# A change to a kernel

A Trainium2 kernel in raw Bass. Each change is traced through the code before it is run; then its result is given, and at the end why.

## The inputs

From the reference program:

~~~python
kernel_name = 'mk_recurrent_d1_jaxref_r8_3cf0a1'
~~~

The reference program's inputs, by name, type and shape:

~~~text
L0_attn_x: float32 [8, 512, 128]
L0_attn_W_in: float32 [644, 128]
L0_attn_conv_w: float32 [256, 1, 4]
L0_attn_A_log: float32 [4]
L0_attn_dt_bias: float32 [4]
L0_attn_W_out: float32 [128, 256]
L0_ffn_centroids: float32 [64, 128]
L0_ffn_expert_biases: float32 [64]
L0_ffn_Ws_up: float32 [128, 64]
L0_ffn_Ws_down: float32 [64, 128]
L0_ffn_W_up: float32 [64, 128, 64]
L0_ffn_W_down: float32 [64, 64, 128]
~~~

## The kernel

This version passes the check below. Parts that the changes do not touch are left out, as marked.

~~~python
from contextlib import ExitStack
import concourse.bass as bass
from concourse import mybir
F32 = mybir.dt.float32
F32R = mybir.dt.float32r
ALU = mybir.AluOpType
ACT = mybir.ActivationFunctionType
AX_X = mybir.AxisListType.X
P = 128
LOWEST = -3.4028234e38
LN_EPS = 1e-5
RMS_EPS = 1.1920929e-07
# ... lines 13 to 17 left out
HALF_P = P // 2
BLOCKS = 4
BY_PE = 2
class Signal:
    def __init__(self, sem, per):
        self.sem, self.per = sem, per
    def start(self, eng):
        eng.sem_inc(self.sem, self.per)
    def wait(self, eng, b, k=None):
        k = self.per - 1 if k is None else k
        eng.wait_ge(self.sem, b * self.per + (self.per + k + 1))
# ... lines 29 to 35 stand in the diff
    H = 4
    DI = 2 * D
    HP = DI // H
    N = (w_proj.shape[1] - 2 * DI - H - E) // 3
    F = ws_up.shape[1] // 2
    NP = E // 2
    G = DI // P
# ... lines 43 to 48 left out
    with ctx:
        def sb(name, shape, dt=F32):
            return ctx.enter_context(nc.sbuf_tensor(name, shape, dt))
        def sem(name):
            return ctx.enter_context(nc.semaphore(name))
# ... lines 54 to 59 left out
        wp_hi, wp_lo = sb("wp_hi", [P, w_proj.shape[1]], F32R), sb("wp_lo", [P, w_proj.shape[1]], F32R)
# ... lines 61 to 64 left out
        ident = sb("ident", [P, P])
# ... lines 66 to 72 left out
        cwb = sb("cwb", [P, BLOCKS, 2, T])
        S = sb("S", [P, T])
        x_tok = sb("x_tok", [P, J, D])
        stats = sb("stats", [P, J, 6])
        mv = sb("mv", [P, J, 2])
        var_e = sb("var_e", [P, J])
        rstd = sb("rstd", [P, J])
        xh, xl = sb("xh", [P, 2, T], F32R), sb("xl", [P, 2, T], F32R)
        sz = sb("sz", [P, 2, J, DI])
        btd = sb("btd", [P, J, BTD])
        xraw = sb("xraw", [P, G, T + K - 1])
        xc = sb("xc", [P, G, T])
        bt, ct = sb("bt", [P, T]), sb("ct", [P, T])
# ... lines 86 to 94 left out
        cum = sb("cum", [P, 2 * J * H])
        grown = sb("grown", [P, 2, J, H])
        decay = sb("decay", [P, J, H, P])
# ... lines 98 to 109 left out
        c_pair = sb("c_pair", [P, T], F32R)
        s_pair, s_low = sb("s_pair", [P, J - 1, DI], F32R), sb("s_low", [P, J - 1, DI], F32R)
        prod = sb("prod", [P, DEPTH, T])
        shared = sb("shared", [P, T], F32R)
# ... lines 114 to 120 stand in the diff
        SCAN = [("conv", g) for g in range(G)] + [("bc", 0), ("cum", 0)] + [("between", j) for j in range(J)]
        SCAN += [("xct", 0), ("score", 0), ("xct", 1), ("score", 1)]
        for j in range(J):
            SCAN += [("y", j)]
            if j + 1 < J:
                SCAN += [("delta", j)]
            if j:
                SCAN += [("ygt", j - 1), ("outp", j - 1)]
# ... lines 129 to 141 stand in the diff
            return SLOT[fill[0]][fill[1]]
        assert SCAN == sorted(SCAN, key=slot_of) and ENTER == sorted(ENTER, key=slot_of)
        FILLS = sorted(SCAN + ENTER, key=slot_of)
        place = {f: n for n, f in enumerate(FILLS)}
        per = {}
        for name, _ in FILLS:
            per[name] = per.get(name, 0) + 1
        filled = {name: signal(f"{name}_in_psum", n) for name, n in per.items()}
        def bank_of(name, k=0):
# ... lines 151 to 156 stand in the diff
            part = ENTER if (name, k) in ENTER else SCAN
            n = place[name, k] - RING
            while alone and n >= 0 and FILLS[n] not in part:
                n -= RING
            if alone and n < 0 and part is ENTER:
                return
            turn = 0
            if n < 0:
                turn = -1
                n = max(m for m in range(len(FILLS)) if (m - place[name, k]) % RING == 0)
            before, i = FILLS[n]
            apart_by = turn + (FILLS[n] in ENTER) - ((name, k) in ENTER)
            assert apart_by >= -1
            if apart_by < 0:
                readers[before].wait_previous(pe, b, i)
            else:
                readers[before].wait(pe, b + apart_by if apart_by else b, i)
        rows_landed, conv_landed, w_out_landed = sem("rows_landed"), sem("conv_w_landed"), sem("w_out_landed")
        ws_up_landed, ws_down_landed, w_proj_landed = sem("ws_up_landed"), sem("ws_down_landed"), sem("w_proj_landed")
        s_piece = [sem(f"up_weights_{i}_landed") for i in range(4)]
        s_down = [sem(f"down_weights_{i}_landed") for i in range(2)]
# ... lines 178 to 183 stand in the diff
        s_shared_hi, s_shared_lo = sem("shared_down_high_made"), sem("shared_down_low_made")
        s_passed = sem("lone_waits_passed")
        x_landed = sem("x_landed")
        stats_ready = signal("stats_ready", 2 * J)
        var_ready, rstd_ready = signal("var_ready", 1), signal("rstd_ready", 1)
        xn_ready = signal("xn_ready", J)
        xh_ready, xl_ready = signal("xh_ready", 1), signal("xl_ready", 1)
        sz_ready, btd_ready = signal("silu_z_ready", J), signal("btd_ready", J)
        xraw_ready = signal("xraw_ready", G)
        bt_ready, ct_ready = signal("bt_ready", 1), signal("ct_ready", 1)
# ... lines 194 to 198 left out
        cum_kept = signal("cum_kept", 1)
# ... lines 200 to 206 left out
        cwb_landed = [sem(f"weights_of_block_{i}_landed") for i in range(BLOCKS)]
        smask_ready, mix_ready = signal("masked_scores_ready", J), signal("mix_ready", J)
        xdt_ready, xw_ready = signal("xdt_ready", J), signal("xw_ready", J)
        yint_ready, y_ready = signal("y_inter_ready", J), signal("y_ready", J)
        ss_ready, rs_ready = signal("y_square_sum_ready", J), signal("y_rstd_ready", 3 * J)
        yg_ready, ygt_ready = signal("gated_y_ready", J), signal("gated_y_t_ready", J)
# ... lines 213 to 219 stand in the diff
        u_filled, u_read = signal("up_in_psum", NQ), signal("hidden_ready", NQ)
        prod_ready = signal("weighted_hidden_ready", NQ)
        shared_high_ready = signal("shared_high_part_ready", 1)
        down_done = signal("down_product_done", NQ)
        gate_ready = signal("gate_t_ready", 1)
        fin_step, fin_read = signal("result_step_done", 2), signal("result_stored", 1)
        xres_landed = sem("x_residual_landed")
        stored = sem("result_landed_in_dram")
        block = ctx.enter_context(nc.Block())
        def at(tile, b):
            return tile[:, b % 2, :]
# ... lines 231 to 262 left out
        def first(b):
            return isinstance(b, int) and b == 0
        x_view = x.rearrange("b (j p) d -> b p j d", p=P)
        def dram_at(view, b):
            return view[bass.ds(b, 1), :, :, :].rearrange("a p j d -> (a p) j d")
        C_CONV, C_BC = TOK, TOK + DI
        WP = w_proj.shape[1]
# ... lines 270 to 274 left out
        def u_bank(b, p):
            return bank[U_BANK[(b + p) % len(U_BANK)]]
        def spread_bank(p):
            return bank[(Y_BANK, RING_BANK[place["between", 0] % RING])[p - 1]]
        def up_quarter(q):
            pairs = slice(q * QUARTER, (q + 1) * QUARTER)
            return (w_up[:, q * QUARTER * P:(q + 1) * QUARTER * P], up_hi[:, pairs, :].rearrange("p a t -> p (a t)"),
# ... lines 282 to 284 left out
        def split_low(eng, n):
            src, hi, lo = SPLITS[n]
            eng.wait_ge(s_split_hi, 2 + n + 1)
            eng.tensor_tensor(lo, land[n], hi.bitcast(F32), ALU.subtract).then_inc(s_split_lo, 1)
# ... lines 289 to 295 stand in the diff
                sp.dma_start(out[bass.ds(b, 1), :, :].rearrange("a d t -> (a d) t"), S[:, :]).then_inc(stored, 16)
# ... lines 297 to 303 stand in the diff
                for j in range(2):
                    sp.dma_start(kept[j], cws[j * E:(j + 1) * E, :, :]).then_inc(cw_stored.sem, 16)
                cw_stored.wait(sp, b)
            def spread_weights(b, blocks):
                for i in blocks:
                    if i >= BLOCKS:
                        prod_ready.wait(sp, b, 2 * (i - BLOCKS) + 2)
                    else:
                        prod_ready.wait_previous(sp, b, 2 * (i - BLOCKS) + 2 + NP)
                    kept = cw_rows[bass.ds(b % 2, 1), :, :].rearrange("a (h q) t -> (a h) q t", h=2)
                    pairs = kept[:, 2 * i:2 * i + 2, :].rearrange("h q t -> h (q t)")
                    sp.dma_start(cwb[:, i % BLOCKS, :, :].rearrange("p q t -> p (q t)"),
                                 pairs.unsqueeze(0).to_broadcast([F, 2, 2 * T])).then_inc(cwb_landed[i % BLOCKS], 16)
            def window(b, done, following, loading):
# ... lines 318 to 325 stand in the diff
                if following is not None:
                    store_weights(following)
                    spread_weights(following, range(BLOCKS))
            cw_stored.start(sp)
            load(0)
            sp.dma_start(land_proj, w_proj).then_inc(w_proj_landed, 16)
            def land_down(i):
                sp.dma_start(dn[:, i * HALF:(i + 1) * HALF, :].rearrange("p a t -> p (a t)"),
                             w_down[:, i * HALF * D:(i + 1) * HALF * D]).then_inc(s_down[i], 16)
            for n, (src, hi, lo) in enumerate(SPLITS):
                if n == 3:
                    land_down(0)
# ... lines 338 to 343 stand in the diff
            for b in range(NB):
                window(b, b - 1 if b else None, b + 1 if b + 1 < NB else None, b + 2 if b + 2 < NB else None)
            finish(NB - 1)
        @block.gpsimd
        def _(pool):
            for s in (var_ready, rstd_ready, xw_ready, mix_ready, yg_ready, rs_ready, stated_ready,
                      c_pair_ready, s_parts_ready, spread_ready):
                s.start(pool)
            pool.memset(ident[:, :], 0.0).then_inc(s_const, 1)
# ... lines 353 to 361 left out
            pool.affine_select(out=ident[:, :], in_=ident[:, :], compare_op=ALU.not_equal, fill=1.0, base=0,
# ... lines 363 to 366 left out
            for p in range(BY_PE):
                for j in range(2):
                    expert = j * E + p
                    pool.tensor_tensor(pick[:, p, j, :].rearrange("p (f h) -> p f h", h=2),
                                       ident[:, expert:expert + NP + 1:NP].unsqueeze(1).to_broadcast([P, F, 2]),
                                       ones[:, :].rearrange("p (f h) -> p f h", h=2), ALU.mult).then_inc(s_pick, 1)
            def enter(b):
                yield WHEN["stats"][0]
                stats_ready.wait(pool, b)
                apart(pool)
                pool.tensor_scalar(var_e[:, :], mv[:, :, 1], LN_EPS, None, ALU.add).then_inc(var_ready.sem, 1)
                var_ready.wait(pool, b)
                pool.tensor_tensor(rstd[:, :], var_e[:, :], minus_half[:, :], ALU.pow).then_inc(rstd_ready.sem, 1)
                for j in range(J):
                    yield WHEN["spread"][j]
                    da_step.wait(pool, b)
                    if first(b) and j == 0:
                        pool.wait_ge(s_halves, 1)
                    filled["between"].wait_previous(pool, b, j)
                    for part, mask, spread in ((da_pair, upper_pair[:, :], spread_pair), (da_hi, upper[:, HALF_P:], spread_hi),
                                               (da_lo, upper[:, HALF_P:], spread_lo)):
                        pool.tensor_tensor(spread[:, j, :, :], mask.unsqueeze(1).to_broadcast([P, H, HALF_P]),
                                           part[:, j, :].bitcast(F32).unsqueeze(2).to_broadcast([P, H, HALF_P]), ALU.mult)\
                            .then_inc(spread_ready.sem, 1)
            def scan(b):
                def chunk_inputs(j):
# ... lines 393 to 396 left out
                    pool.tensor_tensor(mix[:, q, :, :], decay[:, j, :, :],
                                       smask[:, q, :].unsqueeze(1).to_broadcast([P, H, P]), ALU.mult).then_inc(mix_ready.sem, 1)
                    xdt_ready.wait(pool, b, j)
                    pool.tensor_tensor(xw[:, q, :].rearrange("p (h n) -> p h n", h=H),
                                       xdt[:, q, :].rearrange("p (h n) -> p h n", h=H),
                                       decay[:, j, :, P - 1:P].to_broadcast([P, H, HP]), ALU.mult).then_inc(xw_ready.sem, 1)
                def decay_state(j):
                    grown_ready.wait(pool, b)
                    state_ready.wait(pool, b, j - 1)
                    pool.tensor_tensor(state_d[:, j - 1, :].rearrange("p (h n) -> p h n", h=H),
                                       state[0:N, j - 1, :].rearrange("p (h n) -> p h n", h=H),
                                       grown[0:N, 1, j, :].unsqueeze(2).to_broadcast([N, H, HP]), ALU.mult)\
                        .then_inc(stated_ready.sem, 1)
                def state_parts(j):
                    state_ready.wait(pool, b, j)
                    filled["y"].wait_previous(pool, b, j + 1)
                    for half_ in range(2):
                        pool.tensor_scalar(s_pair[half_ * N:(half_ + 1) * N, j, :], state[0:N, j, :], 1.0, None, ALU.mult)\
                            .then_inc(s_parts_ready.sem, 1)
                    s_parts_ready.wait(pool, b, 3 * j + 1)
                    pool.tensor_tensor(s_low[0:N, j, :], state[0:N, j, :], s_pair[0:N, j, :].bitcast(F32), ALU.subtract)\
                        .then_inc(s_parts_ready.sem, 1)
                yield WHEN["c_parts"][0]
                ct_ready.wait(pool, b)
                filled["y"].wait_previous(pool, b)
                pool.tensor_scalar(c_pair[0:N, :], ct[0:N, :], 1.0, None, ALU.mult).then_inc(c_pair_ready.sem, 1)
                c_pair_ready.wait(pool, b, 0)
                pool.tensor_tensor(c_pair[N:2 * N, :], ct[0:N, :], c_pair[0:N, :].bitcast(F32), ALU.subtract)\
# ... lines 425 to 428 left out
                for j in range(J):
# ... lines 430 to 433 left out
                    pool.tensor_tensor(yg[:, q, :], y[:, q, :], half(sz, b)[:, j, :], ALU.mult).then_inc(rs_ready.sem, 1)
# ... lines 435 to 439 left out
                    pool.tensor_scalar(sse[:, j:j + 1], ss[:, j:j + 1], 1.0 / DI, RMS_EPS, ALU.mult, ALU.add)\
# ... lines 441 to 444 left out
                    pool.tensor_scalar(yg[:, q, :], yg[:, q, :], rs[:, j:j + 1], None, ALU.mult).then_inc(yg_ready.sem, 1)
                    if j + 2 < J:
                        if j + 1 < J - 1:
                            decay_state(j + 1)
                        yield from chunk_inputs(j + 2)
                pool.sem_inc(stated_ready.sem, 2)
# ... lines 451 to 457 stand in the diff
                    if p == 3 and b:
                        add_residual(b - 1)
                    mixer.advance(p)
                mixer.advance(LAST)
            Mixer(enter(0)).advance(LAST)
            for b in range(NB - 1):
                experts(b, Mixer(merge(scan(b), enter(b + 1))))
            experts(NB - 1, Mixer(scan(NB - 1)))
        @block.scalar
        def _(act):
            for s in (xh_ready, sz_ready, btd_ready, xraw_ready, bt_ready, ct_ready, xc_ready, tap0_done, dt_exp,
# ... lines 469 to 471 left out
            act.dma_start(rows_sb[:, :], rows).then_inc(rows_landed, 16)
            act.dma_start(land_su, ws_up).then_inc(ws_up_landed, 16)
            act.dma_start(conv_sb[:, :, :], conv_w).then_inc(conv_landed, 16)
            act.dma_start(ws_land[:, :], ws_down).then_inc(ws_down_landed, 16)
            act.dma_start(w_out_sb[:, :, :], w_out_t).then_inc(w_out_landed, 16)
            act.wait_ge(w_proj_landed, 16)
            act.activation(wp_hi[:, :], land_proj, ACT.Copy).then_inc(s_split_hi, 1)
            def split_high(n, src, hi):
                act.wait_ge(s_piece[n], 16)
# ... lines 481 to 488 stand in the diff
                    act.activation(half(sz, b)[:, j, :], tok_bank(b, j)[:, 0:DI], ACT.Silu).then_inc(sz_ready.sem, 1)
                for j in range(J):
                    yield SLOT["tok"][j] + 1
                    filled["tok"].wait(act, b, j)
                    if not first(b):
                        gate_of(j)
                    route_step.wait_previous(act, b)
                    filled["delta"].wait_previous(act, b)
                    act.activation(btd[:, j, :], tok_bank(b, j)[:, DI:TOK], ACT.Copy).then_inc(btd_ready.sem, 1)
                yield WHEN["dt_exp"][0]
                dt_step.wait(act, b, 1)
                act.activation(dtu[:, :, :], dtv[:, :, :], ACT.Exp).then_inc(dt_exp.sem, 1)
                btd_ready.wait(act, b)
                route_step.wait_previous(act, b)
                act.activation(sig[:, :, :], btd[:, :, N + H:], ACT.Exp, scale=-1.0).then_inc(affexp_ready.sem, 1)
                yield SLOT["cwt"][0]
                if first(b):
                    for j in range(J):
                        gate_of(j)
                yield SLOT["cwt"][0] + 1
                filled["cwt"].wait(act, b)
                cw_stored.wait_previous(act, b)
                act.activation(cws[:, :, :].rearrange("p k t -> p (k t)"), cwt_bank(b)[:, 0:J // 2 * P], ACT.Copy)\
                    .then_inc(cw_kept.sem, 1)
            def scan(b):
                for g in range(G):
                    yield SLOT["conv"][g] + 1
                    filled["conv"].wait(act, b, g)
                    tap_done[g].wait_previous(act, b)
                    act.activation(xraw[:, g, K - 1:], bank_of("conv", g)[:, :], ACT.Copy).then_inc(xraw_ready.sem, 1)
                    xraw_ready.wait(act, b, g)
                    filled["xct"].wait_previous(act, b)
                    act.activation(xc[:, g, :], xraw[:, g, 0:T], ACT.Identity, scale=conv_sb[:, g, 0:1])\
                        .then_inc(tap0_done.sem, 1)
                yield SLOT["bc"][0] + 2
                filled["bc"].wait(act, b)
                filled["score"].wait_previous(act, b)
                filled["y"].wait_previous(act, b)
                act.activation(bt[0:N, :], bank_of("bc")[0:N, :], ACT.Copy).then_inc(bt_ready.sem, 1)
                act.activation(ct[0:N, :], bank_of("bc")[N:2 * N, :], ACT.Copy, scale=C_SCALE).then_inc(ct_ready.sem, 1)
                def silus():
                    for g in range(G):
                        yield WHEN["xc"][g]
                        tap_done[g].wait(act, b)
                        act.activation(xc[:, g, :], xc[:, g, :], ACT.Silu).then_inc(xc_ready.sem, 1)
                def decays():
                    yield WHEN["decay"][0]
                    cum_kept.wait(act, b)
# ... lines 537 to 542 left out
                    for j in range(J):
                        filled["between"].wait(act, b, j)
# ... lines 545 to 547 left out
                def transposed(j):
                    filled["ygt"].wait(act, b, j)
                    (filled["outp"].wait(act, b, j - 2) if j >= 2 else filled["outp"].wait_previous(act, b, J - 2 + j))
                    act.activation(ygt[:, j % 2, :], bank_of("ygt", j)[:, 0:DI], ACT.Copy).then_inc(ygt_ready.sem, 1)
# ... lines 552 to 564 left out
            def activate(b, p):
# ... lines 566 to 568 left out
                if p == 0:
                    u_read.wait(act, b, 0)
                    down_done.wait_previous(act, b, 0)
                    act.activation(shared[:, :], hid[:, :], ACT.Copy).then_inc(shared_high_ready.sem, 1)
            def gate(b):
                down_done.wait(act, b)
                fin_step.wait_previous(act, b, 0)
                act.activation(gate_t[:, :], bank[Y_BANK][:, :], ACT.Silu).then_inc(gate_ready.sem, 1)
# ... lines 577 to 589 left out
            act.activation(up_hi[:, NP, :], land_su, ACT.Copy).then_inc(s_split_hi, 1)
            act.wait_ge(s_const, CONSTANTS)
            act.activation(later[:, :], upper[:, :], ACT.Copy, scale=-1.0, bias=1.0).then_inc(s_setup, 1)
# ... lines 593 to 595 left out
            act.activation(ws_hi[:, :], ws_land[:, :], ACT.Copy).then_inc(s_shared_hi, 1)
            act.wait_ge(conv_landed, 16)
            split_high(0, SPLITS[0][0], SPLITS[0][1])
            for rows_of in (slice(0, HALF_P), slice(HALF_P, P)):
                act.activation(later_pair[rows_of, :], upper[0:HALF_P, :], ACT.Copy, scale=-1.0, bias=1.0)
                last = act.activation(upper_pair[rows_of, :], upper[0:HALF_P, 0:HALF_P], ACT.Copy)
            last.then_inc(s_halves, 1)
            mixer.advance(WHEN["dt_exp"][0])
# ... lines 604 to 608 left out
            into.advance(SLOT["conv"][1] + 1)
            mixer.advance(SLOT["cwt"][0])
            activate(0, 0)
            mixer.advance(LAST)
            for p in range(1, BY_PE + 1):
                activate(0, p)
                act.wait_ge(s_spread_by_pe, p)
                act.activation(cwb[:, 0, p - 1, :], spread_bank(p)[:, :], ACT.Copy).then_inc(s_first_weights, 1)
            into.advance(SLOT["bc"][0] + 2)
            split_high(1, SPLITS[1][0], SPLITS[1][1])
            experts(0, into, BY_PE + 1)
            for b in range(1, NB - 1):
                experts(b, Mixer(merge(scan(b), enter(b + 1))))
            experts(NB - 1, Mixer(scan(NB - 1)))
            gate(NB - 1)
        @block.vector
        def _(dve):
            for s in (stats_ready, xn_ready, xl_ready, cum_kept, *tap_done, dt_step, biased_ready,
                      top8_ready, replaced_ready, route_step, smask_ready, xdt_ready, yint_ready, y_ready,
                      state_ready, s_kept, da_step, prod_ready,
                      fin_step, fin_read):
                s.start(dve)
            def enter(b):
                yield WHEN["stats"][0]
                dve.wait_ge(x_landed, b * 16 + 16)
                rstd_ready.wait_previous(dve, b)
                for j in range(J):
                    dve.bn_stats(stats[:, j, :], x_tok[:, j, :]).then_inc(stats_ready.sem, 1)
                stats_ready.wait(dve, b, J - 1)
                apart(dve)
                for j in range(J):
                    dve.bn_aggr(mv[:, j, :], stats[:, j, :]).then_inc(stats_ready.sem, 1)
# ... lines 641 to 652 stand in the diff
                dve.tensor_tensor(dtv[:, :, :], btd[:, :, N:N + H],
                                  rows_sb[:, E:E + H].unsqueeze(1).to_broadcast([P, J, H]), ALU.add).then_inc(dt_step.sem, 1)
                dt_step.wait(dve, b, 0)
                dve.tensor_scalar(dtv[:, :, :], dtv[:, :, :], DT_CAP, None, ALU.min).then_inc(dt_step.sem, 1)
                def time_steps():
                    yield WHEN["dt_rest"][0]
                    dt_exp.wait(dve, b)
                    dve.tensor_scalar(dtr[:, :, :], dtu[:, :, :], 2.0, 0.5, ALU.add, ALU.mult).then_inc(dt_step.sem, 1)
# ... lines 661 to 663 left out
                    dve.tensor_tensor(dts[:, :, :], dtr[:, :, :], dtu[:, :, :], ALU.mult).then_inc(dt_step.sem, 1)
                    dt_step.wait(dve, b, 4)
                    dve.scalar_tensor_tensor(dtq[:, :, :], dts[:, :, :], 0.25, dts[:, :, :], ALU.mult, ALU.mult)\
                        .then_inc(dt_step.sem, 1)
                    dt_step.wait(dve, b, 5)
                    dve.tensor_scalar(dtl[:, :, :], dtq[:, :, :], 1.0 / LN_ODD[0], None, ALU.mult).then_inc(dt_step.sem, 1)
                    for n, odd in enumerate(LN_ODD[1:]):
                        dt_step.wait(dve, b, 6 + n)
                        dve.scalar_tensor_tensor(dtl[:, :, :], dtl[:, :, :], 1.0 / odd, (dtq if odd > 1 else dts)[:, :, :],
                                                 ALU.add, ALU.mult).then_inc(dt_step.sem, 1)
# ... lines 674 to 677 left out
                    filled["cum"].wait_previous(dve, b)
                    spread_ready.wait_previous(dve, b)
                    dve.tensor_tensor(da[:, :, :], dt_[:, :, :], neg_a[:, :].unsqueeze(1).to_broadcast([P, J, H]), ALU.mult)\
# ... lines 681 to 684 left out
                    dve.tensor_tensor(da_lo[:, :, :], da[:, :, :], da_hi[:, :, :].bitcast(F32), ALU.subtract).then_inc(da_step.sem, 1)
                    dve.tensor_copy(da_pair[0:HALF_P, :, :], da[0:HALF_P, :, :]).then_inc(da_step.sem, 1)
                    dve.tensor_tensor(da_pair[HALF_P:P, :, :], da[0:HALF_P, :, :], da_hi[0:HALF_P, :, :].bitcast(F32),
                                      ALU.subtract).then_inc(da_step.sem, 1)
                    dve.sem_inc(dt_step.sem, 1)
                def route():
                    yield WHEN["route"][0]
                    btd_ready.wait(dve, b)
                    replaced_ready.wait_previous(dve, b)
                    dve.tensor_tensor(biased[:, :, :], btd[:, :, N + H:],
                                      rows_sb[:, 0:E].unsqueeze(1).to_broadcast([P, J, E]), ALU.add).then_inc(biased_ready.sem, 1)
# ... lines 696 to 699 left out
                    yield WHEN["route"][1]
# ... lines 701 to 704 left out
                def sigmoid():
                    yield WHEN["sigmoid"][0]
                    affexp_ready.wait(dve, b)
                    dve.tensor_scalar(sig[:, :, :], sig[:, :, :], 1.0, None, ALU.add).then_inc(route_step.sem, 1)
# ... lines 709 to 717 left out
                    dve.tensor_tensor(sig[:, :, :], sig[:, :, :], replaced[:, :, :], ALU.mult).then_inc(route_step.sem, 1)
                    route_step.wait(dve, b, J + 2)
                    dve.tensor_reduce(wsum[:, :], sig[:, :, :], AX_X, ALU.add).then_inc(route_step.sem, 1)
                    yield WHEN["sigmoid"][2 + J]
                    route_step.wait(dve, b, J + 3)
                    dve.tensor_scalar(wsum[:, :], wsum[:, :], 1e-8, None, ALU.add).then_inc(route_step.sem, 1)
# ... lines 724 to 732 left out
            def scan(b):
                def convolve(g):
                    for k in range(1, K):
                        yield WHEN["taps"][(K - 1) * g + k - 1]
                        tap_done[g].wait(dve, b, k - 2) if k > 1 else tap0_done.wait(dve, b, g)
                        dve.scalar_tensor_tensor(xc[:, g, :], xraw[:, g, k:k + T], conv_sb[:, g, k:k + 1], xc[:, g, :],
                                                 ALU.mult, ALU.add).then_inc(tap_done[g].sem, 1)
                def keep_cum():
                    yield WHEN["cum"][0]
                    filled["cum"].wait(dve, b)
                    grown_ready.wait_previous(dve, b)
                    dve.tensor_copy(cum[:, :], bank_of("cum")[:, 0:2 * J * H]).then_inc(cum_kept.sem, 1)
                yield from merge(keep_cum(), convolve(0), convolve(1))
                def chunk_inputs(j):
                    q = j % 2
                    filled["xct"].wait(dve, b, j)
                    (filled["y"].wait(dve, b, j - 2) if j >= 2 else filled["y"].wait_previous(dve, b, J - 2 + j))
                    (xw_ready.wait(dve, b, j - 2) if j >= 2 else xw_ready.wait_previous(dve, b, J - 2 + j))
                    dve.tensor_tensor(xdt[:, q, :].rearrange("p (h n) -> p h n", h=H),
                                      bank_of("xct", j)[:, 0:DI].rearrange("p (h n) -> p h n", h=H),
                                      dt_[:, j, :].unsqueeze(2).to_broadcast([P, H, HP]), ALU.mult).then_inc(xdt_ready.sem, 1)
                    filled["score"].wait(dve, b, j)
                    (mix_ready.wait(dve, b, j - 2) if j >= 2 else mix_ready.wait_previous(dve, b, J - 2 + j))
                    dve.tensor_tensor(smask[:, q, :], bank_of("score", j)[:, 0:P], upper[:, :], ALU.mult).then_inc(smask_ready.sem, 1)
                def output(j):
                    filled["outp"].wait(dve, b, j)
# ... lines 759 to 764 left out
                for j in range(J):
                    q = j % 2
                    yield SLOT["y"][j] + 1
                    filled["y"].wait(dve, b, j)
# ... lines 769 to 775 left out
                    if j:
                        grown_ready.wait(dve, b)
                        dve.tensor_tensor(yint[:, q, :].rearrange("p (h n) -> p h n", h=H),
                                          ps[:, DI:2 * DI].rearrange("p (h n) -> p h n", h=H),
                                          grown[:, 0, j, :].unsqueeze(2).to_broadcast([P, H, HP]), ALU.mult).then_inc(yint_ready.sem, 1)
                        yint_ready.wait(dve, b, j)
                        dve.tensor_tensor(y[:, q, :], ps[:, 0:DI], yint[:, q, :], ALU.add).then_inc(y_ready.sem, 1)
# ... lines 783 to 785 left out
                    if j + 1 < J:
                        filled["delta"].wait(dve, b, j)
                        if j == 0:
                            filled["y"].wait_previous(dve, b)
                            stated_ready.wait_previous(dve, b)
                            dve.tensor_copy(state[0:N, 0, :], bank_of("delta", j)[0:N, 0:DI]).then_inc(state_ready.sem, 1)
# ... lines 792 to 804 left out
            def weigh(b, p):
                if p == 0:
                    shared_high_ready.wait(dve, b)
                    dve.tensor_tensor(shared[F:2 * F, :], u_bank(b, 0)[F:2 * F, :], shared[F:2 * F, :].bitcast(F32),
                                      ALU.subtract).then_inc(prod_ready.sem, 1)
# ... lines 810 to 813 left out
                if first(b) and p <= BY_PE:
                    dve.wait_ge(s_first_weights, p)
                elif k % 2 == 0:
                    dve.wait_ge(cwb_landed[i % BLOCKS], b * (NP // 2 // BLOCKS * 16) + 16 * (i // BLOCKS + 1))
                after_use(dve, b, p)
                dve.tensor_tensor(prod[:, p % DEPTH, :], u_bank(b, p)[:, :], cwb[:, i % BLOCKS, k % 2, :], ALU.mult)\
                    .then_inc(prod_ready.sem, 1)
            def finish(b):
                s_kept.wait(dve, b)
                gate_ready.wait(dve, b)
                dve.tensor_tensor(S[:, :], S[:, :], gate_t[:, :], ALU.mult)\
                    .then_inc(fin_step.sem, 1)
            def experts(b, mixer, begun=0):
# ... lines 827 to 833 left out
                if b + 1 < NB:
                    weigh(b + 1, 0)
            mixer = Mixer(enter(0))
            mixer.advance(max(WHEN["stats"][0], WHEN["xn"][0]))
            for n, (whole, hi, lo) in enumerate(((land_proj, wp_hi[:, :], wp_lo[:, :]),
                                                 (land_su, up_hi[:, NP, :], up_lo[:, NP, :]))):
                dve.wait_ge(s_split_hi, n + 1)
                dve.tensor_tensor(lo, whole, hi.bitcast(F32), ALU.subtract).then_inc(s_split_lo, 1)
                mixer.advance(WHEN["xl"][0])
            dve.wait_ge(s_setup, 2)
            dve.tensor_scalar(neg_a[:, :], neg_a[:, :], -1.0, None, ALU.mult).then_inc(s_setup, 1)
            dve.wait_ge(s_shared_hi, 1)
            dve.tensor_tensor(ws_lo[:, :], ws_land[:, :], ws_hi[:, :].bitcast(F32), ALU.subtract).then_inc(s_shared_lo, 1)
# ... lines 847 to 857 left out
            into.advance(WHEN["taps"][2])
            experts(0, into, BY_PE + 1)
            for b in range(1, NB - 1):
                experts(b, Mixer(merge(scan(b), enter(b + 1))))
            experts(NB - 1, Mixer(scan(NB - 1)))
# ... lines 863 to 869 stand in the diff
                s.start(pe)
            def mm3(out_, lhs_hi, lhs_lo, rhs_hi, rhs_lo, start=True, stop=True):
                pe.matmul(out_, lhs_hi, rhs_lo, start=start, stop=False)
                pe.matmul(out_, lhs_lo, rhs_hi, start=False, stop=False)
                return pe.matmul(out_, lhs_hi, rhs_hi, start=False, stop=stop)
# ... lines 875 to 885 stand in the diff
                    yield SLOT["tok"][j]
                    xh_ready.wait(pe, b)
                    xl_ready.wait(pe, b)
                    if not first(b):
                        wait_bank(pe, b, "tok", j)
                    t = slice(j * P, (j + 1) * P)
                    mm3(tok_bank(b, j)[:, 0:TOK], at(xh, b)[:, t], at(xl, b)[:, t], wp_hi[:, 0:TOK], wp_lo[:, 0:TOK])\
                        .then_inc(filled["tok"].sem, 1)
                yield SLOT["cwt"][0]
                if not first(b):
                    wait_bank(pe, b, "cwt", 0)
                route_step.wait(pe, b)
                for k in range(J // 2):
                    last = pe.transpose(cwt_bank(b)[:, k * P:(k + 1) * P],
                                        sig[:, 2 * k:2 * k + 2, :].rearrange("p j e -> p (j e)"), ident[:, :])
                last.then_inc(filled["cwt"].sem, 1)
            def scan(b, alone=False):
                for g in range(G):
                    yield SLOT["conv"][g]
                    wait_bank(pe, b, "conv", g, alone)
                    c = slice(C_CONV + g * P, C_CONV + (g + 1) * P)
                    mm3(bank_of("conv", g)[:, :], wp_hi[:, c], wp_lo[:, c], at(xh, b), at(xl, b)).then_inc(filled["conv"].sem, 1)
                yield SLOT["bc"][0]
                if not first(b):
                    wait_bank(pe, b, "bc", 0, alone)
                c = slice(C_BC, C_BC + 2 * N)
                mm3(bank_of("bc")[:, :], wp_hi[:, c], wp_lo[:, c], at(xh, b), at(xl, b)).then_inc(filled["bc"].sem, 1)
                yield SLOT["cum"][0]
                wait_bank(pe, b, "cum", 0, alone)
                da_step.wait(pe, b)
                da_flat = da[:, :, :].rearrange("p j h -> p (j h)")
                pe.matmul(bank_of("cum")[:, 0:J * H], upper[:, :], da_flat, start=True, stop=True)
                pe.matmul(bank_of("cum")[:, J * H:2 * J * H], ones[:, :], da_flat, start=True, stop=True)\
                    .then_inc(filled["cum"].sem, 1)
                for j in range(J):
                    yield SLOT["between"][j]
                    wait_bank(pe, b, "between", j, alone)
                    if first(b) and j == 0:
# ... lines 924 to 926 left out
                    o = bank_of("between", j)[:, :].rearrange("p (h t) -> p h t", h=H)
                    pe.matmul(o[:, :, 0:HALF_P], later_pair[:, :], spread_pair[:, j, :, :], start=True, stop=True)
                    pe.matmul(o[:, :, HALF_P:], later[:, :], spread_lo[:, j, :, :], start=True, stop=False)
                    pe.matmul(o[:, :, HALF_P:], later[:, :], spread_hi[:, j, :, :], start=False, stop=True)\
                        .then_inc(filled["between"].sem, 1)
                def chunk_inputs(j):
                    t = slice(j * P, (j + 1) * P)
                    wait_bank(pe, b, "xct", j, alone)
                    for g in range(G):
                        xc_ready.wait(pe, b, g)
                        last = pe.transpose(bank_of("xct", j)[:, g * P:(g + 1) * P], xc[:, g, t], ident[:, :])
                    last.then_inc(filled["xct"].sem, 1)
                    wait_bank(pe, b, "score", j, alone)
                    bt_ready.wait(pe, b)
                    ct_ready.wait(pe, b)
                    pe.matmul(bank_of("score", j)[:, 0:P], bt[:, t], ct[:, t], start=True, stop=True)\
                        .then_inc(filled["score"].sem, 1)
                def gated_transpose(j):
                    q = j % 2
                    wait_bank(pe, b, "ygt", j, alone)
                    yg_ready.wait(pe, b, j)
                    for g in range(G):
                        last = pe.transpose(bank_of("ygt", j)[:, g * P:(g + 1) * P], yg[:, q, g * P:(g + 1) * P], ident[:, :])
                    last.then_inc(filled["ygt"].sem, 1)
                def project(j):
                    q = j % 2
                    wait_bank(pe, b, "outp", j, alone)
                    ygt_ready.wait(pe, b, j)
                    for g in range(G):
                        last = pe.matmul(bank_of("outp", j)[:, 0:P], w_out_sb[:, g, :], ygt[:, q, g * P:(g + 1) * P],
                                         start=(g == 0), stop=(g == G - 1))
                    last.then_inc(filled["outp"].sem, 1)
# ... lines 959 to 961 left out
                for j in range(J):
# ... lines 963 to 965 left out
                    wait_bank(pe, b, "y", j, alone)
# ... lines 967 to 969 left out
                    for h in range(H):
                        last = pe.matmul(ps[:, h * HP:(h + 1) * HP], mix[:, q, h, :], xdt[:, q, h * HP:(h + 1) * HP],
                                         start=True, stop=True)
                    if j:
# ... lines 974 to 976 left out
                        last = pe.matmul(ps[:, DI:2 * DI], c_pair[:, t], s_pair[:, j - 1, :], start=False, stop=True)
                    last.then_inc(filled["y"].sem, 1)
                    if j + 1 < J:
                        wait_bank(pe, b, "delta", j, alone)
                        xw_ready.wait(pe, b, j)
                        pe.matmul(bank_of("delta", j)[:, 0:DI], btd[:, j, 0:P], xw[:, q, :], start=True, stop=True)\
                            .then_inc(filled["delta"].sem, 1)
# ... lines 984 to 995 left out
            def up(b, p):
                if p == 0:
                    xh_ready.wait(pe, b)
                    xl_ready.wait(pe, b)
                after(prod_ready, pe, b, p - len(U_BANK)) if p >= len(U_BANK) else \
                    prod_ready.wait_previous(pe, b, p - len(U_BANK) + NQ)
                if b == 0 and p < J:
                    sz_ready.wait(pe, b, p)
                    btd_ready.wait(pe, b, p)
# ... lines 1005 to 1009 left out
                mm3(u_bank(b, p)[:, :], up_hi[:, k, :], up_lo[:, k, :], at(xh, b), at(xl, b)).then_inc(u_filled.sem, 1)
            def down(b, p):
# ... lines 1012 to 1016 left out
                if p == 0:
# ... lines 1018 to 1020 left out
                    pe.matmul(bank[Y_BANK][:, :], ws_hi[:, :], shared[:, :], start=False, stop=False).then_inc(down_done.sem, 1)
# ... lines 1022 to 1040 left out
            def spread_on_pe(p):
                cw_kept.wait(pe, 0)
                pe.wait_ge(s_pick, 2 * BY_PE)
                if spread_bank(p) is not bank[Y_BANK]:
                    xraw_ready.wait(pe, 0)
                out_ = spread_bank(p)[:, :].rearrange("p (k j t) -> p j k t", k=J // 2, j=2)
                for j in range(2):
                    last = pe.matmul(out_[:, j], pick[:, p - 1, j, :], cws[:, :, :], start=True, stop=True)
                last.then_inc(s_spread_by_pe, 1)
# ... lines 1050 to 1053 left out
            mixer, into = Mixer(enter(0, alone=True)), Mixer(merge(scan(0), enter(1)))
            mixer.advance(SLOT["xnt"][0])
            turn_over(KEEP_WARM["transposes"])
            mixer.advance(SLOT["tok"][J - 1])
            into.advance(SLOT["bc"][0])
# ... lines 1059 to 1069 left out
            for b in range(1, NB - 1):
                experts(b, Mixer(merge(scan(b), enter(b + 1))))
            experts(NB - 1, Mixer(scan(NB - 1, alone=True)))
def kernel(**inputs):
# ... lines 1074 to 1077 left out
    w_in = a["L0_attn_W_in"].T
    w_out = a["L0_attn_W_out"].T
    cent = a["L0_ffn_centroids"].T
    D, DI = w_in.shape[0], w_out.shape[0]
    E, _, F = a["L0_ffn_W_up"].shape
    H = a["L0_attn_A_log"].shape[0]
    N = (w_in.shape[1] - 2 * DI - H) // 2
    z, xc, B, C, dt = np.split(w_in, [DI, 2 * DI, 2 * DI + N, 2 * DI + 2 * N], axis=1)
    row = np.concatenate([a["L0_ffn_expert_biases"], a["L0_attn_dt_bias"], a["L0_attn_A_log"]])
    arrays = {
        "x": a["L0_attn_x"],
        "x_t": a["L0_attn_x"].transpose(0, 2, 1),
        "w_proj": np.concatenate([z, B, dt, cent, xc, B, C], axis=1),
        "w_out_t": w_out.reshape(DI // 128, 128, D).transpose(1, 0, 2),
        "conv_w": a["L0_attn_conv_w"].reshape(DI // 128, 128, -1).transpose(1, 0, 2),
        "rows": np.broadcast_to(row, (128, row.size)),
        "w_up": a["L0_ffn_W_up"].reshape(2, E // 2, D, F).transpose(2, 1, 3, 0).reshape(D, E * F),
        "w_down": a["L0_ffn_W_down"].reshape(2, E // 2, F, D).transpose(2, 0, 1, 3).reshape(2 * F, (E // 2) * D),
        "ws_up": np.concatenate([a["L0_ffn_Ws_up"]] * 2, axis=1),
        "ws_down": np.concatenate([a["L0_ffn_Ws_down"]] * 2, axis=0),
    }
    arrays = {k: np.ascontiguousarray(v) for k, v in arrays.items()}
    nc = bacc.Bacc("TRN2", target_bir_lowering=False, num_devices=1, dynamic_dma_scratch_size=1024)
# ... lines 1101 to 1106 stand in the diff
~~~

## The check

Each version is built for the chip and then run in the instruction-level simulator with its race detector on. The run must end, and the outputs must be finite and agree with the reference within bounds. A version can fail by a data race, a semaphore race, a deadlock, NaN or inf, wrong values, a read of memory that it has not written, or a refusal by the build. The simulator fills memory that was never written with NaN and refuses most reads of bytes that still belong to an earlier tile. The race detector takes semaphore waits and drains, with what follows from them, as order. Queue order serves between TensorE's matmuls and transposes, except in the row-tile case below; on another engine it does not order a compute instruction's write after an earlier compute instruction's read, whatever the distance. It also counts as data races, when nothing orders them, two engines on one PSUM bank and 32-partition quadrant, reads included; two matmuls from different row tiles of one tiling mode into one bank and quadrant; and two Pool instructions in which different Q7 cores both read or both write the same 16 partitions, the cores being counted from each operand's start partition. A wait on an engine's compute instruction covers its earlier compute instructions. Most reads of SBUF or PSUM bytes last written under another tensor's name are refused, padding included.

## Change 1, to the kernel above

~~~diff
--- before.py
+++ after.py
@@ -29,7 +29,7 @@
     def wait_previous(self, eng, b, k=None):
         k = self.per - 1 if k is None else k
         eng.wait_ge(self.sem, b * self.per + (k + 1))
-def build(nc, x, x_t, w_proj, w_out_t, conv_w, rows, w_up, w_down, ws_up, ws_down, cw_rows, out):
+def build(nc, x, x_t, w_proj, w_out_t, conv_w, rows, w_up, w_down, ws_up, ws_down, cw_rows, stat_rows, out):
     NB, T, D = x.shape
     J = T // P
     E = rows.shape[1] - 8
@@ -114,7 +114,8 @@
         pick = sb("pick", [P, BY_PE, 2, P])
         gate_t = sb("gate_t", [P, T])
         landing = sb("landing", [P, 3, NP // 4 * P])
-        x_res = sb("x_res", [P, T])
+        x_feat = sb("x_feat", [P, 2, T])
+        stat_b, xn = sb("stat_b", [P, 2, T]), sb("xn", [P, T])
         bank = [ctx.enter_context(nc.psum_tensor(f"bank{i}", [P, 512], F32)) for i in range(8)]
         U_BANK, RING_BANK, Y_BANK = (3, 4, 5, 6), (0, 1, 2), 7
         U_LEAD = 3
@@ -129,13 +130,13 @@
             if j + 2 < J:
                 SCAN += [("xct", j + 2), ("score", j + 2)]
         SCAN += [("ygt", J - 1), ("outp", J - 1)]
-        ENTER = [("xnt", 0)] + [("tok", j) for j in range(J)] + [("cwt", 0)]
+        ENTER = [("tok", j) for j in range(J)] + [("cwt", 0)]
         SLOT = {"conv": [1, 1], "bc": [1], "cum": [2], "between": [2, 3, 4, 5], "xct": [8, 10, 14, 19],
                 "score": [8, 10, 14, 19], "y": [12, 15, 19, 22], "delta": [12, 15, 19], "ygt": [17, 19, 22, 25],
                 "outp": [18, 22, 24, 30], "xnt": [15], "tok": [20, 20, 20, 21], "cwt": [29]}
         DOWN_SLOT = [2, 3, 4, 4, 6, 7, 7, 9, 11, 12, 12, 13, 15, 16, 16, 18, 19, 20, 20, 20, 24, 24, 24, 25, 26,
                      27, 30, 31, 31, 32, 33, 35, 35]
-        WHEN = {"c_parts": [7], "cum": [4], "taps": [2, 3, 3, 4, 4, 5], "xc": [5, 7], "spread": [32, 32, 33, 33], "decay": [6], "stats": [12],
+        WHEN = {"c_parts": [7], "cum": [4], "taps": [2, 3, 3, 4, 4, 5], "xc": [5, 7], "spread": [32, 32, 33, 33], "decay": [6], "stats": [10],
                 "xn": [15], "xl": [16], "dt": [22], "dt_exp": [23], "dt_rest": [31], "route": [22, 23],
                 "sigmoid": [23, 24, 25, 26, 27, 27, 28]}
         def slot_of(fill):
@@ -151,6 +152,8 @@
             return bank[RING_BANK[place[name, k] % RING]]
         def tok_bank(b, j):
             return bank[U_BANK[j]] if first(b) else bank_of("tok", j)
+        def normed(b):
+            return bank[U_BANK[0]][:, :] if first(b) else xn[:, :]
         def cwt_bank(b):
             return bank[Y_BANK] if first(b) else bank_of("cwt")
         def wait_bank(pe, b, name, k=0, alone=False):
@@ -178,6 +181,8 @@
         s_const = sem("constants_made")
         s_split_hi, s_split_lo = sem("weight_high_parts_made"), sem("weight_low_parts_made")
         s_setup = sem("setup_made")
+        s_first_x = sem("first_x_in_psum")
+        stat_stored, stat_landed = sem("stats_stored_in_dram"), sem("stats_of_all_rows_landed")
         s_halves = sem("half_masks_made")
         s_pick = sem("pick_matrices_made")
         s_spread_by_pe, s_first_weights = sem("first_weights_spread_in_psum"), sem("first_weights_kept")
@@ -213,7 +218,7 @@
         stated_ready, state_ready = signal("state_decayed", J), signal("state_ready", J)
         c_pair_ready, s_parts_ready = signal("c_parts_ready", 2), signal("state_parts_ready", 3 * (J - 1))
         s_kept = signal("s_kept", J)
-        readers = {"xnt": xl_ready, "tok": btd_ready, "conv": xraw_ready, "bc": ct_ready, "cum": cum_kept,
+        readers = {"tok": btd_ready, "conv": xraw_ready, "bc": ct_ready, "cum": cum_kept,
                    "between": decay_ready, "cwt": cw_kept, "xct": xdt_ready, "score": smask_ready, "y": y_ready,
                    "delta": state_ready, "ygt": ygt_ready, "outp": s_kept}
         NQ = NP + 1
@@ -289,7 +294,10 @@
         @block.sync
         def _(sp):
             def load(b):
-                filled["xnt"].wait_previous(sp, b)
+                if b == 1:
+                    sp.wait_ge(s_first_x, 1)
+                elif b:
+                    stats_ready.wait(sp, b - 1)
                 sp.dma_start(x_tok[:, :, :], dram_at(x_view, b)).then_inc(x_landed, 16)
             def finish(b):
                 fin_step.wait(sp, b)
@@ -297,7 +305,15 @@
                 sp.wait_ge(stored, b * 16 + 16)
                 sp.sem_inc(fin_read.sem, 1)
             def load_residual(b):
-                sp.dma_start(x_res[:, :], x_t[bass.ds(b, 1), :, :].rearrange("a d t -> (a d) t")).then_inc(xres_landed, 16)
+                sp.dma_start(at(x_feat, b), x_t[bass.ds(b, 1), :, :].rearrange("a d t -> (a d) t")).then_inc(xres_landed, 16)
+            def spread_stats(b):
+                rstd_ready.wait(sp, b)
+                rows_of = stat_rows.rearrange("k (j p) -> k p j", p=P)
+                sp.dma_start(rows_of[0], mv[:, :, 0]).then_inc(stat_stored, 16)
+                sp.dma_start(rows_of[1], rstd[:, :]).then_inc(stat_stored, 16)
+                sp.wait_ge(stat_stored, 32 * b)
+                sp.dma_start(stat_b[:, :, :].rearrange("p k t -> p (k t)"),
+                             stat_rows.rearrange("k t -> (k t)").unsqueeze(0).to_broadcast([P, 2 * T])).then_inc(stat_landed, 16)
             def store_weights(b):
                 cw_kept.wait(sp, b)
                 kept = cw_rows[bass.ds(b % 2, 1), :, :].rearrange("a e (k j t) -> (a j) e k t", k=J // 2, j=2)
@@ -318,8 +334,12 @@
                 spread_weights(b, range(BLOCKS, BLOCKS + 2))
                 if done is not None:
                     finish(done)
-                load_residual(b)
-                spread_weights(b, range(BLOCKS + 2, 11))
+                if b + 1 < NB:
+                    load_residual(b + 1)
+                spread_weights(b, range(BLOCKS + 2, 9))
+                if b + 1 < NB:
+                    spread_stats(b + 1)
+                spread_weights(b, range(9, 11))
                 if loading is not None:
                     load(loading)
                 spread_weights(b, range(11, NP // 2))
@@ -338,6 +358,7 @@
                 sp.dma_start(land[n], src).then_inc(s_piece[n], 16)
             land_down(1)
             load(1)
+            load_residual(0)
             sp.sem_inc(cwb_landed[0], 16)
             store_weights(0)
             spread_weights(0, range(BY_PE // 2, BLOCKS))
@@ -451,7 +472,7 @@
             def add_residual(b):
                 fin_step.wait(pool, b, 0)
                 pool.wait_ge(xres_landed, b * 16 + 16)
-                pool.tensor_tensor(S[:, :], S[:, :], x_res[:, :], ALU.add)\
+                pool.tensor_tensor(S[:, :], S[:, :], at(x_feat, b), ALU.add)\
                     .then_inc(fin_step.sem, 1)
             def experts(b, mixer):
                 for p in range(NQ + 1):
@@ -481,8 +502,11 @@
                 act.activation(hi, land[n], ACT.Copy).then_inc(s_split_hi, 1)
             def enter(b):
                 yield SLOT["xnt"][0] + 1
-                filled["xnt"].wait(act, b)
-                act.activation(at(xh, b), bank_of("xnt")[:, :], ACT.Copy).then_inc(xh_ready.sem, 1)
+                if first(b):
+                    act.wait_ge(s_first_x, 1)
+                else:
+                    xn_ready.wait(act, b)
+                act.activation(at(xh, b), normed(b), ACT.Copy).then_inc(xh_ready.sem, 1)
                 def gate_of(j):
                     if not first(b):
                         yg_ready.wait_previous(act, b - 1, j)
@@ -641,12 +665,18 @@
                 stats_ready.wait(dve, b)
                 yield WHEN["xn"][0]
                 rstd_ready.wait(dve, b)
-                for j in range(J):
+                if not first(b):
+                    dve.wait_ge(stat_landed, 16 * b)
+                    dve.wait_ge(xres_landed, b * 16 + 16)
+                    dve.tensor_tensor(xn[:, :], at(x_feat, b), stat_b[:, 0, :], ALU.subtract).then_inc(xn_ready.sem, 1)
+                    xn_ready.wait(dve, b, 0)
+                    dve.tensor_tensor(xn[:, :], xn[:, :], stat_b[:, 1, :], ALU.mult).then_inc(xn_ready.sem, J - 1)
+                for j in range(J if first(b) else 0):
                     dve.tensor_scalar(x_tok[:, j, :], x_tok[:, j, :], mv[:, j, 0:1], rstd[:, j:j + 1],
                                       ALU.subtract, ALU.mult).then_inc(xn_ready.sem, 1)
                 yield WHEN["xl"][0]
                 xh_ready.wait(dve, b)
-                dve.tensor_tensor(at(xl, b), bank_of("xnt")[:, :], at(xh, b).bitcast(F32), ALU.subtract).then_inc(xl_ready.sem, 1)
+                dve.tensor_tensor(at(xl, b), normed(b), at(xh, b).bitcast(F32), ALU.subtract).then_inc(xl_ready.sem, 1)
                 yield WHEN["dt"][0]
                 btd_ready.wait(dve, b)
                 dt_exp.wait_previous(dve, b)
@@ -863,7 +893,7 @@
             finish(NB - 1)
             fin_step.wait(dve, NB - 1, 0)
             dve.wait_ge(xres_landed, NB * 16)
-            dve.tensor_tensor(S[:, :], S[:, :], x_res[:, :], ALU.add).then_inc(fin_step.sem, 1)
+            dve.tensor_tensor(S[:, :], S[:, :], at(x_feat, NB - 1), ALU.add).then_inc(fin_step.sem, 1)
         @block.tensor
         def _(pe):
             for s in (*filled.values(), u_filled, down_done):
@@ -875,11 +905,11 @@
             pe.wait_ge(s_const, CONSTANTS)
             def enter(b, alone=False):
                 yield SLOT["xnt"][0]
-                wait_bank(pe, b, "xnt", 0, alone)
-                for j in range(J):
+                for j in range(J if first(b) else 0):
                     xn_ready.wait(pe, b, j)
-                    last = pe.transpose(bank_of("xnt")[:, j * P:(j + 1) * P], x_tok[:, j, :], ident[:, :])
-                last.then_inc(filled["xnt"].sem, 1)
+                    last = pe.transpose(normed(b)[:, j * P:(j + 1) * P], x_tok[:, j, :], ident[:, :])
+                if first(b):
+                    last.then_inc(s_first_x, 1)
                 if alone:
                     pe.wait_ge(s_split_lo, 1)
                 for j in range(J):
@@ -1101,6 +1131,7 @@
     args = [nc.dram_tensor(k, v.shape, F32, kind="ExternalInput").ap() for k, v in arrays.items()]
     out = nc.dram_tensor("out", arrays["x_t"].shape, F32, kind="ExternalOutput").ap()
     cw_rows = nc.dram_tensor("cw_rows", [2, E, a["L0_attn_x"].shape[1]], F32).ap()
-    build(nc, *args, cw_rows, out)
+    stat_rows = nc.dram_tensor("stat_rows", [2, a["L0_attn_x"].shape[1]], F32).ap()
+    build(nc, *args, cw_rows, stat_rows, out)
     r = run_bass_kernel_spmd(nc, [arrays], core_ids=[0])
     return np.ascontiguousarray(r.results[0]["out"].transpose(0, 2, 1))
~~~

### Trace

1. The hunks, in order.
   - `build` gains DRAM `stat_rows` [2, T].
   - SBUF `x_res` becomes `x_feat` [P, 2, T]; `stat_b` and `xn` are added.
   - `ENTER` loses `("xnt", 0)`, which renumbers the PSUM ring. `WHEN["stats"]` moves from 12 to 10.
   - `normed(b)` is bank 3 for block 0, else `xn`.
   - Semaphores `s_first_x`, `stat_stored` and `stat_landed` are added, and `readers` drops xnt.
   - `load` gets new waits; `load_residual` is double buffered; `spread_stats` is added and the window reordered.
   - `load_residual(0)` moves to the prologue, and Pool's residual operand changes.
   - ACT makes `xh` from `normed(b)`. DVE makes `xn` and `xl`, and its last residual operand changes.
   - PE transposes for block 0 only. The host adds `stat_rows`.

2. `stat_b`, `stat_rows`, `mv`: can block 2's stores overtake block 1's broadcast? `rstd_ready.wait(sp, 2)` follows Pool, which follows `stats_ready` of block 2 from DVE. DVE passed `dve.wait_ge(stat_landed, 16 * b)` with 16 before that, and its reads of `stat_b` are earlier instructions. `stat_stored` reaches 32 for block 1 from two DMAs and the wait asks for the full 32. The layout t = j*128 + p matches on both sides. The ordering closes.

3. `x_feat`: `load_residual(b + 1)` overwrites block b-1's half. It stands after `finish(b-1)`, whose `fin_step.wait` covers Pool's add. DMAs 0 and 1 share `xres_landed`; can Pool's wait for 16 be met by a mixture? DVE waits for 32 in `enter(1)`, and Pool passes `da_step.wait(pool, 1)` before `add_residual(0)`, so both have landed by then. Closed.

4. `x_tok`: `load(1)` waits for `s_first_x`, after the PE transposes. `load(2)` waits for `stats_ready` of block 1 (8 + 8 + 8 = 24), after the only reads. Closed.

5. `xh` and `xl` lose the ordering that came through `filled["xnt"]`. ACT waited for tok, conv and bc fills of the block two back, and printed reads of the up products come through `u_filled`, though `activate`'s wait line is left out. `xn` is rewritten after DVE waited for `btd_ready`, which follows PE's `xl_ready` wait. In block 0, bank 3 holds the transposes and then tok 0; PE waits for `xh_ready` and `xl_ready` before that matmul. No fault is shown. `turn_over`'s bank is in left-out lines.

6. `.then_inc(xn_ready.sem, J - 1)` adds 3 on a compute instruction. The Trainium skill's overview says that compute semaphores increment by 1. Whether the builder refuses 3 is not shown. The sum, 1 + 3 = 4 per block, agrees with `per` = J.

7. The ring. `RING_BANK` has three banks, so the ring length is 3. SCAN has 2 conv + bc + cum + 4 between + 4 xct + 4 score + 4 y + 3 delta + 4 ygt + 4 outp = 31. ENTER had 6 entries and now has 5, so FILLS goes from 37 to 36. Sorted by slot, the new places are: conv 0, 1; bc 2; cum 3; between 4 to 7; xct0, score0 8, 9; xct1, score1 10, 11; y0, delta0 12, 13; xct2, score2 14, 15; y1, delta1 16, 17; ygt0 18; outp0 19; xct3, score3, y2, delta2, ygt1 20 to 24; tok0 to tok3 25 to 28; outp1, y3, ygt2 29 to 31; outp2 32; ygt3 33; cwt 34; outp3 35.

8. Which fill does each early one wait on? For `n < 0`, `n = max(m ... if (m - place[name, k]) % RING == 0)`.
   - Old: conv0 → 36 (outp3), conv1 → 34 (ygt3), bc → 35 (cwt).
   - New: conv0 → 33 (ygt3), conv1 → 34 (cwt), bc → 35 (outp3).

   So cwt has moved from bc's predecessor to conv1's.

9. Does this matter in block 0? For conv1, `turn` is -1 and `FILLS[34]` is in ENTER while conv is not: apart_by = -1 + 1 - 0 = 0. The branch taken is `readers[before].wait(pe, b, i)`, that is `cw_kept.wait(pe, 0, 0)`, with value 0*1 + (1 + 0 + 1) = 2. The starting increment gives 1, so the second must come from block 0's own cwt copy on ACT. It is no previous-turn wait that the start satisfies.

10. Is there a guard? bc has `if not first(b):` before `wait_bank`, which hid this wait in the old numbering. The conv loop calls `wait_bank(pe, b, "conv", g, alone)` with no guard, and `alone` is False in `scan(0)`. Old conv1 took ygt3, apart_by = -1, so `wait_previous`, met by the start.

11. Can `cw_kept` reach 2 in time? PE's prologue runs `mixer.advance(SLOT["tok"][J - 1])`, up to slot 21, then `into.advance(SLOT["bc"][0])`, slot 1. The first must include slot 21 for tok 3, so advance is inclusive and the second issues conv0 and conv1. The cwt transposes of `enter(0)` yield `SLOT["cwt"][0]` = 29 and have not been issued on that queue. ACT increments `cw_kept` only after `filled["cwt"].wait(act, b)`, which needs those transposes. PE holds at conv1 for `cw_kept` ≥ 2, while the transposes stand behind it.

12. Could ACT be freed some other way? ACT also does `into.advance(SLOT["conv"][1] + 1)` before `mixer.advance(SLOT["cwt"][0])`, so it waits for `filled["conv"]` of conv1, which PE never issues. This closes a second arm of the same cycle.

13. Later blocks: with b ≥ 1, conv1 waits for `cw_kept` of block b, produced by `enter(b)` in the preceding merge. That is satisfiable. Only block 0 hangs.

14. Weighing: the cycle PE conv1 → `cw_kept` → ACT → `filled["cwt"]` → a later PE instruction exists on every schedule and is met in the prologue. The increment by 3 is a lesser doubt about the build. The forecast is a hang in block 0.

Verdict before the run: it deadlocks (chance of passing: 4 in 100).

### Result

The version was refused by the build.

~~~text
ValueError: Your last dimension for stat_rows ap.ap=[[1, 128], [128, 4]] isn't contiguous! This results in O(n) DMAs for 1 element each. Fix or silence with `dma_start(..., allow_slow_non_contiguous=True)` or `with nc.allow_non_contiguous_dma(reason=...)`, which add [1, 1] padding
  line 294, in build: @block.sync
  line 366, in _: window(b, b - 1 if b else None, b + 1 if b + 1 < NB else None, b + 2 if b + 2 < NB else None)
  line 341, in window: spread_stats(b + 1)
  line 312, in spread_stats: sp.dma_start(rows_of[0], mv[:, :, 0]).then_inc(stat_stored, 16)
~~~

## Trying a fix

The message shows `stat_rows` as `[[1, 128], [128, 4]]`: `rows_of[0]` keeps token j*128+p, so a partition's four values lie 128 apart. `spread_stats` wrote this layout. `rows_of[1]` repeats it, and `mv[:, :, 0]` steps by two. Each partition's run must be contiguous on both sides, unless the call permits otherwise. Pool can put rstd into `mv[:, :, 1]`, after `var_ready`; whole rows of `mv` are then stored, and DVE undoes the (p, j) order while reading `stat_b`. No space is added. Two hidden faults, one of them only suspected, are mended too. Steps 9 to 12 found conv1's block-0 wait for `cw_kept`; it gets bc's guard. `load_residual(1)` follows DMA 0 without a wait for `xres_landed`; the load now waits for its predecessor.

~~~diff
--- before.py
+++ after.py
@@ -77,5 +77,4 @@
         mv = sb("mv", [P, J, 2])
         var_e = sb("var_e", [P, J])
-        rstd = sb("rstd", [P, J])
         xh, xl = sb("xh", [P, 2, T], F32R), sb("xl", [P, 2, T], F32R)
         sz = sb("sz", [P, 2, J, DI])
@@ -116,5 +115,5 @@
         landing = sb("landing", [P, 3, NP // 4 * P])
         x_feat = sb("x_feat", [P, 2, T])
-        stat_b, xn = sb("stat_b", [P, 2, T]), sb("xn", [P, T])
+        stat_b, xn = sb("stat_b", [P, P, J, 2]), sb("xn", [P, T])
         bank = [ctx.enter_context(nc.psum_tensor(f"bank{i}", [P, 512], F32)) for i in range(8)]
         U_BANK, RING_BANK, Y_BANK = (3, 4, 5, 6), (0, 1, 2), 7
@@ -306,13 +305,13 @@
                 sp.sem_inc(fin_read.sem, 1)
             def load_residual(b):
+                if b:
+                    sp.wait_ge(xres_landed, b * 16)
                 sp.dma_start(at(x_feat, b), x_t[bass.ds(b, 1), :, :].rearrange("a d t -> (a d) t")).then_inc(xres_landed, 16)
             def spread_stats(b):
                 rstd_ready.wait(sp, b)
-                rows_of = stat_rows.rearrange("k (j p) -> k p j", p=P)
-                sp.dma_start(rows_of[0], mv[:, :, 0]).then_inc(stat_stored, 16)
-                sp.dma_start(rows_of[1], rstd[:, :]).then_inc(stat_stored, 16)
-                sp.wait_ge(stat_stored, 32 * b)
-                sp.dma_start(stat_b[:, :, :].rearrange("p k t -> p (k t)"),
-                             stat_rows.rearrange("k t -> (k t)").unsqueeze(0).to_broadcast([P, 2 * T])).then_inc(stat_landed, 16)
+                sp.dma_start(stat_rows, mv[:, :, :].rearrange("p j k -> p (j k)")).then_inc(stat_stored, 16)
+                sp.wait_ge(stat_stored, 16 * b)
+                sp.dma_start(stat_b[:, :, :, :].rearrange("q p j k -> q (p j k)"),
+                             stat_rows.rearrange("p c -> (p c)").unsqueeze(0).to_broadcast([P, 2 * T])).then_inc(stat_landed, 16)
             def store_weights(b):
                 cw_kept.wait(sp, b)
@@ -398,5 +397,5 @@
                 pool.tensor_scalar(var_e[:, :], mv[:, :, 1], LN_EPS, None, ALU.add).then_inc(var_ready.sem, 1)
                 var_ready.wait(pool, b)
-                pool.tensor_tensor(rstd[:, :], var_e[:, :], minus_half[:, :], ALU.pow).then_inc(rstd_ready.sem, 1)
+                pool.tensor_tensor(mv[:, :, 1], var_e[:, :], minus_half[:, :], ALU.pow).then_inc(rstd_ready.sem, 1)
                 for j in range(J):
                     yield WHEN["spread"][j]
@@ -669,9 +668,12 @@
                     dve.wait_ge(stat_landed, 16 * b)
                     dve.wait_ge(xres_landed, b * 16 + 16)
-                    dve.tensor_tensor(xn[:, :], at(x_feat, b), stat_b[:, 0, :], ALU.subtract).then_inc(xn_ready.sem, 1)
+                    xn_by_chunk = xn[:, :].rearrange("q (j p) -> q j p", p=P)
+                    dve.tensor_tensor(xn_by_chunk, at(x_feat, b).rearrange("q (j p) -> q j p", p=P),
+                                      stat_b[:, :, :, 0].rearrange("q p j -> q j p"), ALU.subtract).then_inc(xn_ready.sem, 1)
                     xn_ready.wait(dve, b, 0)
-                    dve.tensor_tensor(xn[:, :], xn[:, :], stat_b[:, 1, :], ALU.mult).then_inc(xn_ready.sem, J - 1)
+                    dve.tensor_tensor(xn_by_chunk, xn_by_chunk,
+                                      stat_b[:, :, :, 1].rearrange("q p j -> q j p"), ALU.mult).then_inc(xn_ready.sem, J - 1)
                 for j in range(J if first(b) else 0):
-                    dve.tensor_scalar(x_tok[:, j, :], x_tok[:, j, :], mv[:, j, 0:1], rstd[:, j:j + 1],
+                    dve.tensor_scalar(x_tok[:, j, :], x_tok[:, j, :], mv[:, j, 0:1], mv[:, j, 1:2],
                                       ALU.subtract, ALU.mult).then_inc(xn_ready.sem, 1)
                 yield WHEN["xl"][0]
@@ -933,5 +935,6 @@
                 for g in range(G):
                     yield SLOT["conv"][g]
-                    wait_bank(pe, b, "conv", g, alone)
+                    if not first(b):
+                        wait_bank(pe, b, "conv", g, alone)
                     c = slice(C_CONV + g * P, C_CONV + (g + 1) * P)
                     mm3(bank_of("conv", g)[:, :], wp_hi[:, c], wp_lo[:, c], at(xh, b), at(xl, b)).then_inc(filled["conv"].sem, 1)
@@ -1132,5 +1135,5 @@
     out = nc.dram_tensor("out", arrays["x_t"].shape, F32, kind="ExternalOutput").ap()
     cw_rows = nc.dram_tensor("cw_rows", [2, E, a["L0_attn_x"].shape[1]], F32).ap()
-    stat_rows = nc.dram_tensor("stat_rows", [2, a["L0_attn_x"].shape[1]], F32).ap()
+    stat_rows = nc.dram_tensor("stat_rows", [P, 2 * a["L0_attn_x"].shape[1] // P], F32).ap()
     build(nc, *args, cw_rows, stat_rows, out)
     r = run_bass_kernel_spmd(nc, [arrays], core_ids=[0])
~~~

Both sides of the store are now 128 contiguous rows of eight floats, and the broadcast is one contiguous run. One store per block makes the count 16*b. DVE waits for `stat_landed` before the next `bn_aggr`, so `mv` is not overwritten early. The guard removes block 0's cycle. Doubts remain: the increment by 3, the renumbered ring in later blocks, and the bank of `turn_over`, which is left out. A pass is more likely than not. Chance of passing: 62 in 100.

The patched version passed the check.

The run confirms that the refusal is cured; the patched version was not run on a chip. No run tested the conv guard alone. The tries' second "hidden" fault lets no data be read early: DVE's wait for 32 in `enter(1)` counts both increments and, as step 3 says, precedes Pool's wait for 16. The wait in `load_residual` orders DMA 1 after DMA 0 without need. "on both sides" is untested: the message names only `stat_rows`.

## Why change 1 failed

The deciding rule comes from the message: in a raw Bass kernel such as this one, `dma_start` refuses a last dimension that is not contiguous, unless `allow_slow_non_contiguous=True` or `nc.allow_non_contiguous_dma` permits it. The Trainium skill's page "DMA: Bandwidth & Descriptors" gives the ground: such a dimension lowers to one descriptor per element. Before the change the statistics stayed in SBUF, where DVE read them as `[P, 1]` scalars beside the token-major `x_tok`, so no DMA had to carry them.

On a chip. The build refuses this version, so no program exists and nothing reaches a chip.

The trace in hindsight. Step 2 met the place and passed it: "The layout t = j*128 + p matches on both sides." It checked where the bytes go, not the steps of the pattern given to `dma_start`, and assumed that the new DMAs were legal. `x_view` also swaps j and p, but keeps d last and contiguous.

Step 14 then put a hang first, although a refusal by the build comes before any wait is run. Step 6's doubt was unfounded: the patched version keeps `.then_inc(xn_ready.sem, J - 1)` and passes.

Steps 7 to 12 recount correctly: 36 fills, cwt at 34, and conv1 of block 0 waiting for `cw_kept` ≥ 2 ahead of the transposes that feed it. That hang was not run, being hidden by the refusal, but it is likely; the order in which PE issues conv1 and the transposes rests on `Mixer`, whose code is left out. The patched version does not have it, since `if not first(b):` now guards the conv `wait_bank`.

To carry over. When a change adds a `dma_start` on a rearranged or sliced view, write out each [step, count] pair and check that the last dimension is contiguous, or that the call permits otherwise, before tracing any semaphores.
